# A change to a kernel

A Trainium2 kernel in raw Bass. Each change is traced through the code before it is run; then its result is given, and at the end why.

## The inputs

From the reference program:

~~~python
kernel_name = 'mk_xattn_ffn_d2_seqx_r4_080c63'
~~~

The reference program's inputs, by name, type and shape:

~~~text
x: float32 [16, 128, 512]
ctx_2048: float32 [16, 128, 512]
mask_BxS2_bk0: bool [16, 128]
mask_Bx1xSxS_fk0: float32 [16, 1, 128, 128]
L0_ffn_w_gate: float32 [2048, 512]
L0_ffn_w_up: float32 [2048, 512]
L0_ffn_w_down: float32 [512, 2048]
L1_xattn_Wq: float32 [512, 512]
L1_xattn_Wk: float32 [512, 512]
L1_xattn_Wv: float32 [512, 512]
L1_xattn_Wo: float32 [512, 512]
L1_xattn_gate: float32 [1, 32, 1, 1]
L1_ffn_gate_w: float32 [12, 512]
L1_ffn_w1: float32 [12, 64, 512]
L1_ffn_w2: float32 [12, 512, 64]
L1_ffn_w3: float32 [12, 64, 512]
~~~

## The kernel

This version passes the check below. Parts that the changes do not touch are left out, as marked.

~~~python
from contextlib import ExitStack
import numpy as np
import concourse.bass as bass
from concourse import mybir
ALU = mybir.AluOpType
ACT = mybir.ActivationFunctionType
F32 = mybir.dt.float32
F16 = mybir.dt.float16
BF16 = mybir.dt.bfloat16
U8 = mybir.dt.uint8
AX = mybir.AxisListType.X
P = 128
B = 16
D = 512
KT = D // P
F = 2048
FC = F // 512
FT = F // P
WN = 4
WCH = D * F // P // WN
H = 32
HD = D // H
NG = 16
E = 12
EF = 64
EH = E * EF
HALF = EH // 2
ET = EH // P
TOPK = 2
CAP = int(np.ceil(B * P / E * 1.25))
# ... lines 31 to 44 stand in the diff
        return t[:, bass.ds(self.at(1), 1)]
def wait(eng, sem, value):
    if not (isinstance(value, int) and value <= 0):
# ... lines 48 to 54 stand in the diff
        step(at, sum(t >= s for s in stages)) if stages else step(at)
    pairs = (B - lag - 1) // 2
    last = lag + 1 + 2 * pairs
    for t in range(lag + 1):
# ... lines 59 to 64 stand in the diff
    for t in range(last, B + lag):
        staged(t, static(t))
class Link:
    def __init__(self, eng, sem, per=0):
        self.eng, self.sem, self.per, self.n, self.b = eng, sem, per, 0, None
    def start(self, b):
        assert self.n in (0, self.per), (self.sem, self.n)
        self.b, self.n = b, 0
    def __call__(self, ins):
        self.n += 1
        ins.then_inc(self.sem, 1)
        self.eng.wait_ge(self.sem, self.n if self.b is None else self.b.at(self.per, self.n))
def bc(ap, shape):
    return ap.broadcast_to(shape)
def build(nc, x_in, ctx_in, ctxT_in, mmask_in, amaskT, wg_in, wu_in, wd_in, wq_in, wk_in, wv_in, wo_in,
          hgate_in, gw_in, w1_in, w3_in, w2_in, rope_in, out):
    with ExitStack() as ctx:
        def sb(name, shape, dt=F32, at=ctx):
            return at.enter_context(nc.sbuf_tensor(name, shape, dt))
        used_sems = []
        def sem(name):
            used_sems.append(nc.alloc_semaphore(name=name))
            return used_sems[-1]
        bank = [ctx.enter_context(nc.psum_tensor(f"bank{i}", [P, 512], F32)) for i in range(8)]
# ... lines 89 to 91 left out
        ident_f = sb("ident_f", [P, P])
        ident_h = sb("ident_h", [P, P], F16)
        ident_b = sb("ident_b", [P, P], BF16)
        stats = sb("stats", [P, B, 6])
        mean = sb("mean", [P, B])
        var = sb("var", [P, B])
        rstd = sb("rstd", [P, B])
# ... lines 99 to 103 left out
        def finish_stats(eng, link):
            link(eng.tensor_tensor(t16[0][:], stats[:, :, 1], stats[:, :, 4], ALU.add))
            link(eng.tensor_scalar(mean[:], t16[0][:], 0.5, None, ALU.mult))
            link(eng.tensor_tensor(t16[1][:], stats[:, :, 1], stats[:, :, 4], ALU.subtract))
            link(eng.tensor_tensor(t16[2][:], t16[1][:], t16[1][:], ALU.mult))
            link(eng.tensor_tensor(t16[0][:], stats[:, :, 2], stats[:, :, 5], ALU.add))
            link(eng.tensor_scalar(t16[0][:], t16[0][:], 1.0 / D, None, ALU.mult))
            link(eng.scalar_tensor_tensor(var[:], t16[2][:], 0.25, t16[0][:], ALU.mult, ALU.add))
            return eng.tensor_scalar(vare[:], var[:], LN_EPS, None, ALU.add)
        attn_w = sb("attn_w", [P, 4, 2, KT, D], F16)
        wmean = sb("wmean", [P, 3])
        tern_at = ExitStack()
        tern = [sb(n, [P, KT, F], BF16, tern_at) for n in ("wg_t", "wu_t")] + [sb("wd_t", [P, FT, D], BF16, tern_at)]
# ... lines 117 to 127 left out
        with ExitStack() as part:
# ... lines 129 to 169 left out
            block = part.enter_context(nc.Block())
            @block.sync
            def _(sp):
                sp.dma_start(mask_words[:],
                             mmask_in.rearrange("b m -> (b m)").partition_broadcast(P)).then_inc(mask_loaded, 16)
                def step(at):
                    if b := at(0):
                        settle(sp, root_set)
                        wait(sp, p1_stats, b.at(1, -1))
                        n = bass.ds(b.at(1), 1)
                        sp.dma_start(b.of(x), x_in[n, :, :].rearrange("a p d -> (a p) d")).then_inc(x_loaded[b.p], 16)
                        settle(sp, root_set)
                        wait(sp, p1_scores, b.at(1, -1))
                        sp.dma_start(ctxT[b.p][:], ctxT_in[n, :, :].rearrange("a (k p) m -> p (a k) m", p=P))\
                            .then_inc(ctxT_loaded[b.p], 16)
                    if b := at(1):
                        settle(sp, root_set)
                        wait(sp, p1_read, b.at(1, -1))
                        sp.dma_start(ctxn[b.p][:], ctx_in[bass.ds(b.at(1), 1), :, :].rearrange("a p d -> (a p) d"))\
                            .then_inc(ctxn_loaded[b.p], 16)
                run_steps(sp, 1, step)
            @block.scalar
            def _(act):
                def step(at, stage):
# ... lines 194 to 204 left out
                    if b := at(2):
                        act.wait_ge(p1_prT, b.at(1, 1))
                        wait(act, p1_read, b.at(1, -1))
                        nc.scalar.activation(prT[b.p][:], bank[4 + b.p][:, 0:P], ACT.Copy).then_inc(p1_prTs, 1)
# ... lines 209 to 212 left out
                    if (b := at(0)) and stage:
# ... lines 214 to 217 left out
                        nc.scalar.activation(scrap, raw[m][:, bass.ds(b.at(WCH, -WCH * WN * stage), WCH)], ACT.Abs,
                                             accum_out=wsum[:, m, bass.ds(n, 1)]).then_inc(w_abs, 1)
# ... lines 220 to 227 left out
            def _(pool):
                nc.gpsimd.memset(root[:], -0.5).then_inc(root_set, 1)
                nc.gpsimd.memset(ones, 1.0).then_inc(w_ones, 1)
                pool.wait_ge(root_set, 1)
                for n, t in enumerate((ident_f, ident_h, ident_b)):
                    nc.gpsimd.memset(t[:], 0.0).then_inc(ident_zero, 1)
                    pool.wait_ge(ident_zero, n + 1)
                    nc.gpsimd.affine_select(out=t[:], in_=t[:], compare_op=ALU.not_equal, fill=1.0, base=0,
                                            pattern=[[-1, P]], channel_multiplier=1).then_inc(ident_ready, 1)
                def step(at):
                    if b := at(0):
                        pool.wait_ge(p1_stats, b.at(1, 1))
                        wait(pool, p1_xn, b.at(1, -1))
                        nc.gpsimd.tensor_tensor(rs[b.p][:], ve[b.p][:], root[:, 0:1], ALU.pow)\
                            .then_inc(p1_rstd, 1)
                run_steps(pool, 0, step)
            @block.vector
            def _(dve):
# ... lines 246 to 250 left out
                def step(at):
                    if b := at(2):
# ... lines 253 to 257 left out
                        nc.vector.tensor_reduce(nmx[b.p][:], sm[b.p][:], AX, ALU.max, negate=True).then_inc(p1_max, 1)
                    if b := at(1):
                        dve.wait_ge(p1_rstd, b.at(1, 1))
                        wait(dve, p1_xT, b.at(1, -1))
                        nc.vector.tensor_scalar(xn[b.p][:], b.of(x), mv[b.p][:, 0:1], rs[b.p][:, 0:1],
                                                ALU.subtract, ALU.mult).then_inc(p1_xn, 1)
# ... lines 264 to 306 left out
            def _(pe):
                pe.wait_ge(ident_ready, 3)
                pe.wait_ge(w_ones, 1)
                def step(at):
                    if b := at(1):
                        pe.wait_ge(p1_xn, b.at(1, 1))
                        wait(pe, p1_xTs, b.at(1, -1))
                        for k in range(KT):
                            ins = nc.tensor.transpose(bank[b.p][:, k * P:(k + 1) * P], xn[b.p][:, k * P:(k + 1) * P],
# ... lines 316 to 321 left out
                    if b := at(1):
# ... lines 323 to 325 left out
                        for k in range(KT):
                            ins = nc.tensor.matmul(bank[2 + b.p][:, 0:P], xnT[b.p][:, k, :], ctxT[b.p][:, k, :],
# ... lines 328 to 340 left out
        with ExitStack() as part:
# ... lines 342 to 394 left out
            BT, BG, BU, BH, BD = 0, (1, 2), (3, 4), (5, 6), 7
            @block.sync
            def _(sp):
                for m, w in enumerate((wq_in, wk_in, wv_in, wo_in)):
                    if m >= 2:
                        sp.wait_ge(aw_split, m - 1)
                    sp.dma_start(aw[m % 2][:].rearrange("p (k n) -> p k n", k=KT),
                                 w.rearrange("(k p) n -> p k n", p=P)).then_inc(aw_loaded[m % 2], 16)
# ... lines 403 to 420 left out
                def step(at):
                    if b := at(0):
                        rms(b)
                        if b.i is None and b.off < 4:
                            split(b.off)
# ... lines 426 to 499 left out
                def hidden(b, c):
                    s = slice(c * 512, (c + 1) * 512)
                    dve.wait_ge(silu_done, b.at(FC, c + 1))
                    dve.wait_ge(up_done, b.at(FC, c + 1))
                    nc.vector.tensor_tensor(h[b.p][:, s], sg[c % 2][:], bank[BU[c % 2]][:], ALU.mult)\
                        .then_inc(h_done, 1)
                    dve.wait_ge(h_done, b.at(FC, c + 1))
                    nc.vector.tensor_reduce(am4[b.p][:, c:c + 1], h[b.p][:, s], AX, ALU.max,
                                            apply_absolute_value=True).then_inc(amax_done, 1)
# ... lines 509 to 598 left out
                def step(at):
                    if b := at(1):
                        gate_up(b)
                    if b := at(0):
                        transpose_x(b)
                    if b := at(3):
                        down(b)
                    if b := at(2):
                        transpose_h(b)
                run_steps(pe, 3, step)
        tern_at.close()
        moe_raw = sb("moe_raw", [P, 3, KT * EH])
        with ExitStack() as part:
# ... lines 612 to 646 left out
            BS, BP, BO, BGEN = (0, 1), (2, 3), (4, 5), (6, 7)
# ... lines 648 to 653 left out
                def step(at):
                    if b := at(0):
                        settle(sp, vaug_set)
                        wait(sp, ctx_split, b.at(1, -1))
                        n = bass.ds(b.at(1), 1)
                        sp.dma_start(ctxf[b.p][:], ctxT_in[n, :, :].rearrange("a (k p) m -> p (a k) m", p=P))\
                            .then_inc(s_in[b.p], 16)
                        settle(sp, vaug_set)
                        wait(sp, s_free, b.at(8, -8))
                        sp.dma_start(amask[b.p][:], amaskT[n, :, :].rearrange("a q k -> (a q) k"))\
                            .then_inc(s_in[b.p], 16)
                        if b.i is None and b.off == 1:
                            for j, (w, kt) in enumerate(((w1_in, KT), (w3_in, KT), (w2_in, ET))):
                                sp.dma_start(moe_raw[:, j, :].rearrange("p (k n) -> p k n", k=kt),
                                             w.rearrange("(k p) n -> p k n", p=P)).then_inc(moe_loaded, 16)
                run_steps(sp, 1, step)
            @block.gpsimd
            def _(pool):
# ... lines 672 to 698 left out
                def subtract(b, n):
# ... lines 700 to 703 left out
                def step(at):
                    b0, b1 = at(0), at(1)
                    if b0:
                        split_ctx(b0)
                        lr.start(b0)
                    for n in range(10):
                        if b1 and n < 8:
                            subtract(b1, n)
                        if b0 and 4 <= n < 7:
                            rotate(b0, 0, n - 4, q_out, (q_hi, q_lo), q_rot)
                        if b0 and n >= 7:
                            rotate(b0, 1, n - 7, k_out, (k_hi, k_lo), k_rot)
                run_steps(pool, 2, step)
            @block.scalar
            def _(act):
# ... lines 719 to 746 left out
                def high(b, j, src, arrived, turned, done):
                    act.wait_ge(arrived, b.at(1, 1))
                    wait(act, turned, b.at(2))
                    dst = stack[j][:, :, 0:2, :] if j == 0 else stack[j][:, :, 0:4:2, :]
# ... lines 751 to 801 left out
            def _(dve):
# ... lines 803 to 818 left out
                def adapter_max(b, n):
# ... lines 820 to 825 left out
                    nc.vector.tensor_tensor(sm4[i][:], s, bc(mx4[i][:].rearrange("p (h a) -> p h a", a=1), [P, 4, P]),
                                            ALU.subtract).then_inc(sub_dve, 1)
                def norm(b, c):
# ... lines 829 to 834 left out
                    if c < 2:
                        wait(dve, otr_done, b.at(1))
                        nc.vector.tensor_tensor(o[:, hs, :], g[:, :, 0:HD], rzb, ALU.mult).then_inc(norm_done, 1)
                    else:
                        ln(nc.vector.tensor_tensor(rz16[:], rz16[:], tg[:, hs], ALU.mult))
                        ln(nc.vector.tensor_tensor(oad[:], g[:, :, 0:HD], rzb, ALU.mult))
                        nc.vector.tensor_tensor(o[:, hs, :], o[:, hs, :], oad[:], ALU.add).then_inc(norm_done, 1)
                def low(b, j, src, hi, turned, done):
                    dve.wait_ge(hi, b.at(1, 1))
# ... lines 844 to 846 left out
                    nc.vector.tensor_tensor(bot, bc(src.rearrange("p h (a d) -> p h a d", a=1), [P, H, 2, HD]), top,
                                            ALU.subtract).then_inc(done, 1)
                def copy_stack(b, j, turned):
                    dve.wait_ge(turned, b.at(2, 2))
                    wait(dve, s_done, b.at(NG, -NG))
                    nc.vector.tensor_copy(stT[b.p][j][:, 8:16, :].rearrange("p k t -> p (k t)"),
                                          bank16(BGEN[1], F16)).then_inc(st_dve, 1)
                def step(at):
# ... lines 855 to 857 left out
                    for n in range(NG):
                        if n == 0 and b0:
                            wait(dve, xT_done, b0.at(1))
                            nc.vector.tensor_scalar(lnx[:], b0.of(x), b0.col(mean), b0.col(rstd),
                                                    ALU.subtract, ALU.mult).then_inc(ln_done, 1)
# ... lines 863 to 884 left out
                        if n == 11 and b2:
                            dve.wait_ge(wo_done, b2.at(1, 1))
                            nc.vector.tensor_tensor(b2.of(x), bank[BGEN[0]][:], b2.of(x), ALU.add).then_inc(p3_x, 1)
                        if 12 <= n < 15 and b0:
                            copy_stack(b0, n - 12, (tq_done, tk_done, ta_done)[n - 12])
                        if n == 15 and b2:
                            dve.wait_ge(p3_x, b2.at(1, 1))
                            nc.vector.bn_stats(b2.of(stats), b2.of(x)).then_inc(p3_done, 1)
                run_steps(dve, 2, step)
            @block.tensor
            def _(pe):
                pe.wait_ge(vaug_set, 8)
                def project(g, parts, m, done):
                    hi, lo = parts
                    whi, wlo = attn_w[:, m, 0], attn_w[:, m, 1]
                    for k in range(KT):
                        nc.tensor.matmul(bank[g][:], hi[:, k, :], whi[:, k, :], start=(k == 0), stop=False)
                        nc.tensor.matmul(bank[g][:], hi[:, k, :], wlo[:, k, :], start=False, stop=False)
                        ins = nc.tensor.matmul(bank[g][:], lo[:, k, :], whi[:, k, :], start=False, stop=(k == KT - 1))
                    ins.then_inc(done, 1)
                def scores(b, n):
                    u, e = n % 8 // 2, n % 2
                    rows = slice(64 * e, 64 * e + 64)
# ... lines 908 to 916 left out
                    for j in range(4):
                        ins = nc.tensor.matmul(bank[BS[e]][:, j * P:(j + 1) * P], stT[b.p][0][rows, 4 * u + j, :],
                                               stT[b.p][1 if n < 8 else 2][rows, 4 * u + j, :], start=True, stop=True)
                    ins.then_inc(s_done, 1)
                def turn_probs(b, n):
                    pe.wait_ge(exp_done, b.at(NG, n + 1))
                    wait(pe, t_out, b.at(NG, n - 1))
                    for j in range(4):
                        ins = nc.tensor.transpose(bank[BP[n % 2]][:, j * P:(j + 1) * P], sm4[n % 4][:, j, :], ident_f[:])
                    ins.then_inc(t_done, 1)
                def read_values(b, n):
# ... lines 928 to 934 left out
                    for j in range(4):
                        ins = nc.tensor.matmul(bank[BO[c % 2]][32 * j:32 * j + 32, g * P:(g + 1) * P],
                                               vaug[b.p][n // 8][:, 4 * (n % 8) + j, :], pT[n % 2][:, j, :],
                                               start=True, stop=True)
                    ins.then_inc(pv_done, 1)
                def turn_back(b, c, g):
                    pe.wait_ge(o_out, b.at(4, c + 1))
                    for i in range(4):
                        ins = nc.tensor.transpose(bank[g][:, i * P:(i + 1) * P], oT[:, c, i * P:(i + 1) * P], ident_f[:])
                    ins.then_inc(bt_done, 1)
                def turn_stack(b, j, hi, lo, turned):
                    pe.wait_ge(hi, b.at(1, 1))
                    pe.wait_ge(lo, b.at(1, 1))
                    flat = stack[j][:].rearrange("p h s d -> p (h s d)")
                    for half in range(2):
                        if j == 0 and half:
                            pe.wait_ge(av_out, b.at(1, 1))
                        for k in range(8):
                            ins = nc.tensor.transpose(bank16(BGEN[half], F16)[:, k * P:(k + 1) * P],
                                                      flat[:, (8 * half + k) * P:(8 * half + k + 1) * P], ident_h[:])
                        ins.then_inc(turned, 1)
                def general(at, n):
                    b0, b1, b2 = at(0), at(1), at(2)
                    g0, g1 = BGEN
                    if n == 1 and b0:
                        pe.wait_ge(ln_done, b0.at(1, 1))
                        wait(pe, st_dve, b0.at(3))
                        for k in range(KT):
                            ins = nc.tensor.transpose(bank[g1][:, k * P:(k + 1) * P], lnx[:, k * P:(k + 1) * P], ident_f[:])
                        ins.then_inc(xT_done, 1)
# ... lines 965 to 986 left out
                    if n == 8 and b2:
                        pe.wait_ge(norm_done, b2.at(4, 4))
                        for k in range(KT):
                            ins = nc.tensor.transpose(bank[g0][:, k * P:(k + 1) * P],
                                                      o[:].rearrange("p h d -> p (h d)")[:, k * P:(k + 1) * P], ident_f[:])
                        ins.then_inc(otr_done, 1)
# ... lines 993 to 1007 left out
                        pe.wait_ge(st_dve, b0.at(3, 1))
                        turn_stack(b0, 1, k_hi, k_lo, tk_done)
                    if n == 14 and b0:
                        pe.wait_ge(st_act, b0.at(3, 2))
                        pe.wait_ge(st_dve, b0.at(3, 2))
                        turn_stack(b0, 2, ak_hi, ak_lo, ta_done)
                def step(at):
                    for n in range(NG):
                        if b := at(1):
                            scores(b, n)
                        general(at, n)
                        b, m = group(at, n, 2)
                        if b:
                            turn_probs(b, m)
                        b, m = group(at, n, 3)
                        if b:
                            read_values(b, m)
                run_steps(pe, 2, step)
        used_sems.remove(moe_loaded)
# ... lines 1027 to 1083 stand in the diff
                finish_stats(nc.vector, link).then_inc(p4_var, 1)
                dve.wait_ge(gw_loaded, 16)
# ... lines 1086 to 1167 stand in the diff
            block = part.enter_context(nc.Block())
# ... lines 1169 to 1198 stand in the diff
                        wait(act, y_done, b.at(1, -1))
                        hi = hTp[b.p][0][:].rearrange("p k t -> p (k t)")
                        nc.scalar.activation(hi[:, 0:CUT], bank[2 * b.p][:], ACT.Copy)
                        nc.scalar.activation(hi[:, CUT:EH], bank[2 * b.p + 1][:, 0:EH - CUT], ACT.Copy).then_inc(h_hi, 1)
# ... lines 1203 to 1268 stand in the diff
                        wait(pe, h_lo, b.at(1, -1))
                        for k in range(ET):
                            dst = bank[2 * b.p + k // 4][:, (k % 4) * P:(k % 4 + 1) * P]
                            ins = nc.tensor.transpose(dst, hw[b.p][:, k * P:(k + 1) * P], ident_f[:])
# ... lines 1273 to 1279 stand in the diff
                            nc.tensor.matmul(bank[4 + b.p][:], hi[:, k, :], w2p[:, 0, k, :], start=(k == 0), stop=False)
                            nc.tensor.matmul(bank[4 + b.p][:], hi[:, k, :], w2p[:, 1, k, :], start=False, stop=False)
                            ins = nc.tensor.matmul(bank[4 + b.p][:], lo[:, k, :], w2p[:, 0, k, :], start=False,
                                                   stop=(k == ET - 1))
                        ins.then_inc(y_done, 1)
                run_steps(pe, 1, step)
def rope_tables():
    inv = 1.0 / 10000.0 ** (np.arange(0, HD, 2, dtype=np.float32) / HD)
    freqs = np.outer(np.arange(P, dtype=np.float32), inv)
    emb = np.concatenate([freqs, freqs], -1)
    cos, sin = np.cos(emb), np.sin(emb)
    sin[:, :HD // 2] *= -1
    scale = np.float32(HD ** -0.5)
    iota = np.broadcast_to(np.arange(E), (P, E))
    return np.concatenate([cos * scale, sin * scale, cos, sin, iota], -1).astype(np.float32)
def stack_order():
    order = np.empty(H, np.int64)
    for head in range(H):
        n, j = divmod(head, 4)
        order[2 * (4 * (n // 2) + j) + n % 2] = head
    return (order[:, None] * HD + np.arange(HD)).ravel()
def kernel(**inputs):
# ... lines 1302 to 1305 left out
    arrays = {
# ... lines 1307 to 1320 left out
        "w1": a["L1_ffn_w1"].reshape(EH, D).T,
        "w3": a["L1_ffn_w3"].reshape(EH, D).T,
        "w2": a["L1_ffn_w2"].transpose(0, 2, 1).reshape(EH, D),
# ... lines 1324 to 1333 left out
~~~

## The check

Each version is built for the chip and then run in the instruction-level simulator with its race detector on. The run must end, and the outputs must be finite and agree with the reference within bounds. A version can fail by a data race, a semaphore race, a deadlock, NaN or inf, wrong values, a read of memory that it has not written, or a refusal by the build. The simulator fills memory that was never written with NaN and refuses most reads of bytes that still belong to an earlier tile.

## Change 1, to the kernel above

~~~diff
--- before.py
+++ after.py
@@ -31,14 +31,16 @@
 MAGIC = 1.5 * 2.0 ** 23
 LN_EPS, RMS_EPS, Q_EPS = 1e-5, 1e-6, 1e-5
 class Batch:
-    def __init__(self, i, off):
-        self.i, self.off, self.p = i, off, off % 2
+    def __init__(self, i, off, stride=2):
+        self.i, self.off, self.p, self.stride = i, off, off % 2, stride
     def at(self, per, more=0):
         n = per * self.off + more
-        return n if self.i is None else self.i * (2 * per) + n
+        return n if self.i is None else self.i * (self.stride * per) + n
     def turn(self, per, more=0):
         n = per * (self.off // 2) + more
-        return n if self.i is None else self.i * per + n
+        return n if self.i is None else self.i * (self.stride // 2 * per) + n
+    def pair(self):
+        return [Batch(self.i, 2 * self.off + v, 2 * self.stride) for v in range(2)]
     def of(self, t):
         return t[:, bass.ds(self.at(1), 1), :].rearrange("p a n -> p (a n)")
     def col(self, t):
@@ -48,7 +50,7 @@
         eng.wait_ge(sem, value)
 def settle(eng, sem):
     eng.wait_ge(sem, 1)
-def run_steps(eng, lag, step, stages=()):
+def run_steps(eng, lag, step, stages=(), between=None):
     def static(t):
         return lambda k: Batch(None, t - k) if 0 <= t - k < B else None
     def staged(t, at):
@@ -59,6 +61,8 @@
         staged(t, static(t))
     starts = [lag + 1] + [s for s in stages if lag + 1 < s < last]
     for first, end in zip(starts, starts[1:] + [last]):
+        if between and first in stages:
+            between(stages.index(first) + 1)
         with eng.Fori(0, (end - first) // 2) as i:
             for u in range(2):
                 staged(first, lambda k, u=u: Batch(i, first + u - k))
@@ -1027,57 +1031,99 @@
         nc.clear_and_free_semaphores(used_sems)
         used_sems = [moe_loaded]
         nc.all_engine_barrier()
+        xT4 = attn_w[:].rearrange("p m s k n -> p (m s k n)").rearrange("p (b j c) -> p b j c", b=B, j=2)
         w2p = sb("w2p", [P, 2, ET, D], F16)
         hid = sb("hid", [P, B, EH])
-        logits = sb("logits", [P, B, E])
-        moe_link = sem("moe_link")
+        wt = sb("wt", [P, B, E])
+        w2_split = sem("w2_split")
         with ExitStack() as part:
             w13 = sb("w13", [P, 2, 2, KT, EH], F16, part)
             gwf = sb("gwf", [P, KT, E], F32, part)
             gwp = sb("gwp", [P, 2, KT, E], F16, part)
             l4x = [sb(f"l4x{i}", [P, D], F32, part) for i in range(2)]
-            xT4 = [[sb(f"xT4_{i}_{j}", [P, KT, P], F16, part) for j in range(2)] for i in range(2)]
             za = [sb(f"za{i}", [P, HALF], F32, part) for i in range(2)]
             z = [sb(f"z{i}", [P, EH], F32, part) for i in range(2)]
+            def r3(name):
+                return sb(name, [P, B, E], F32, part)
+            logits, eq, lg2 = r3("logits"), r3("eq"), r3("lg2")
+            iota = sb("iota", [P, E], F32, part)
+            oh = sb("oh", [P, TOPK, B, E], F32, part)
+            ohb = sb("ohb", [P, TOPK, B, E], BF16, part)
+            COUNTS = TOPK * B * E
+            pos = moe_raw[:, 0, 0:COUNTS].rearrange("p (s e) -> p s e", e=E)
+            tot, cum = (moe_raw[:, 0, n * COUNTS:(n + 1) * COUNTS].rearrange("p (e s) -> p e s", e=E) for n in (1, 2))
+            cand = moe_raw[:, 0, 3 * COUNTS:3 * COUNTS + B * E].rearrange("p (b e) -> p b e", e=E)
+            m = [sb(f"m{i}", [P, B], F32, part) for i in range(4)]
+            rw = [sb(f"rw{i}", [P, B], F32, part) for i in range(3)]
+            tri = sb("tri", [P, P], BF16, part)
+            one = sb("one", [P, P], BF16, part)
+            segs = sb("segs", [P, E, TOPK * B], F32, part)
             gw_loaded, w_high, w_low, p4_link, p4_var, p4_rstd, gw_high, gw_split = (
                 sem(n) for n in ("gw_loaded", "w_high", "w_low", "p4_link", "p4_var", "p4_rstd", "gw_high", "gw_split"))
             p4_xn, p4_xT, p4_hi, p4_lo, lg_done, lg_out, a_done, b_done, a_out, z_done, hid_done = (
                 sem(n) for n in ("p4_xn", "p4_xT", "p4_hi", "p4_lo", "lg_done", "lg_out", "a_done", "b_done",
                                  "a_out", "z_done", "hid_done"))
+            iota_loaded, tri_zero, tri_ready, segs_zero, segs_ready, rt_link, rt_diff, rt_exp, rt_oh, rt_tot = (
+                sem(n) for n in ("iota_loaded", "tri_zero", "tri_ready", "segs_zero", "segs_ready", "rt_link", "rt_diff",
+                                 "rt_exp", "rt_oh", "rt_tot"))
             block = part.enter_context(nc.Block())
+            STAGES = (B // 2, B // 2 + 2, B // 2 + 4, B // 2 + 6)
+            BLG, BA, BB, BTRI, BONE = 2, (3, 4), (5, 6), 0, 7
             def w_part(j, hl):
                 t = w13[:, j, hl] if j < 2 else w2p[:, hl]
                 return t.rearrange("p k n -> p (k n)")
+            def rows(b, j):
+                return xT4[:, bass.ds(b.at(1), 1), j, :].rearrange("p a n -> p (a n)")
             @block.sync
             def _(sp):
                 sp.dma_start(gwf[:], gw_in.rearrange("(k p) e -> p k e", p=P)).then_inc(gw_loaded, 16)
+                sp.dma_start(iota[:], rope_in[:, 4 * HD:4 * HD + E]).then_inc(iota_loaded, 16)
             @block.gpsimd
             def _(pool):
+                pool.wait_ge(moe_loaded, 48)
+                nc.gpsimd.tensor_copy(w_part(1, 0), moe_raw[:, 1, :]).then_inc(w_high, 1)
                 pool.wait_ge(p4_var, 1)
                 nc.gpsimd.tensor_tensor(rstd[:], vare[:], root[:], ALU.pow).then_inc(p4_rstd, 1)
-                pool.wait_ge(moe_loaded, 48)
-                nc.gpsimd.tensor_copy(w_part(2, 0), moe_raw[:, 2, :]).then_inc(moe_link, 1)
-                pool.wait_ge(moe_link, 1)
-                nc.gpsimd.tensor_tensor(w_part(2, 1), moe_raw[:, 2, :], w_part(2, 0), ALU.subtract).then_inc(moe_link, 1)
+                nc.gpsimd.memset(one[:], 1.0).then_inc(tri_zero, 1)
+                nc.gpsimd.memset(tri[:], 1.0).then_inc(tri_zero, 1)
+                pool.wait_ge(tri_zero, 2)
+                nc.gpsimd.affine_select(out=tri[:], in_=tri[:], compare_op=ALU.is_gt, fill=0.0, base=0,
+                                        pattern=[[1, P]], channel_multiplier=-1).then_inc(tri_ready, 1)
+                nc.gpsimd.memset(segs[:], 1.0).then_inc(segs_zero, 1)
+                pool.wait_ge(segs_zero, 1)
+                nc.gpsimd.memset(segs[:, :, 0:1], 0.0).then_inc(segs_ready, 1)
+                nc.gpsimd.tensor_copy(w_part(2, 0), moe_raw[:, 2, :]).then_inc(w2_split, 1)
+                pool.wait_ge(w2_split, 1)
+                nc.gpsimd.tensor_tensor(w_part(2, 1), moe_raw[:, 2, :], w_part(2, 0), ALU.subtract).then_inc(w2_split, 1)
             @block.scalar
             def _(act):
                 act.wait_ge(moe_loaded, 48)
-                for j in range(2):
-                    nc.scalar.activation(w_part(j, 0), moe_raw[:, j, :], ACT.Copy).then_inc(w_high, 1)
-                def step(at):
-                    if b := at(1):
-                        act.wait_ge(p4_xT, b.at(1, 1))
-                        wait(act, b_done, b.at(2, -2))
-                        nc.scalar.activation(xT4[b.p][0][:].rearrange("p k t -> p (k t)"), bank[b.p][:], ACT.Copy)\
-                            .then_inc(p4_hi, 1)
-                    if b := at(2):
-                        for i in range(2):
-                            act.wait_ge(a_done, b.at(2, i + 1))
-                            wait(act, z_done, b.at(2, i - 1))
-                            nc.scalar.activation(za[i][:], bank[3 + i][:, 0:HALF], ACT.Copy).then_inc(a_out, 1)
+                nc.scalar.activation(w_part(0, 0), moe_raw[:, 0, :], ACT.Copy).then_inc(w_high, 1)
+                def z_half(b, i):
+                    act.wait_ge(a_done, b.at(2, i + 1))
+                    wait(act, z_done, b.at(2, i - 1))
+                    nc.scalar.activation(za[i][:], bank[BA[i]][:, 0:HALF], ACT.Copy).then_inc(a_out, 1)
+                def step(at, stage):
+                    if b := at(1):
+                        z_half(b, 0)
+                    if (b := at(0)) and stage == 0:
+                        for c in b.pair():
+                            act.wait_ge(p4_xT, c.at(1, 1))
+                            nc.scalar.activation(rows(c, 0), bank[c.p][:], ACT.Copy).then_inc(p4_hi, 1)
+                    if b := at(1):
+                        z_half(b, 1)
                         act.wait_ge(z_done, b.at(2, 2))
                         nc.scalar.activation(b.of(hid), z[b.p][:], ACT.Silu).then_inc(hid_done, 1)
-                run_steps(act, 2, step)
+                    if (b := at(0)) and stage == 0:
+                        for c in b.pair():
+                            act.wait_ge(lg_done, c.at(1, 1))
+                            nc.scalar.activation(c.of(logits), bank[BLG][:, c.p * P:c.p * P + E], ACT.Copy)\
+                                .then_inc(lg_out, 1)
+                def between(stage):
+                    if stage == 4:
+                        act.wait_ge(rt_diff, 1)
+                        nc.scalar.activation(rw[1][:], rw[0][:], ACT.Exp).then_inc(rt_exp, 1)
+                run_steps(act, 1, step, STAGES, between)
             @block.vector
             def _(dve):
                 link = Link(dve, p4_link)
@@ -1086,82 +1132,129 @@
                 nc.vector.tensor_copy(gwp[:, 0], gwf[:]).then_inc(gw_high, 1)
                 dve.wait_ge(gw_high, 1)
                 nc.vector.tensor_tensor(gwp[:, 1], gwf[:], gwp[:, 0], ALU.subtract).then_inc(gw_split, 1)
-                for j in range(2):
-                    dve.wait_ge(w_high, j + 1)
-                    nc.vector.tensor_tensor(w_part(j, 1), moe_raw[:, j, :], w_part(j, 0), ALU.subtract)\
-                        .then_inc(w_low, 1)
                 dve.wait_ge(p4_rstd, 1)
-                def step(at):
-                    if b := at(0):
-                        wait(dve, p4_xT, b.at(1, -1))
-                        nc.vector.tensor_scalar(l4x[b.p][:], b.of(x), b.col(mean), b.col(rstd),
-                                                ALU.subtract, ALU.mult).then_inc(p4_xn, 1)
-                    if b := at(1):
-                        dve.wait_ge(p4_hi, b.at(1, 1))
-                        nc.vector.tensor_tensor(xT4[b.p][1][:].rearrange("p k t -> p (k t)"), bank[b.p][:],
-                                                xT4[b.p][0][:].rearrange("p k t -> p (k t)"), ALU.subtract)\
-                            .then_inc(p4_lo, 1)
-                    if b := at(2):
-                        dve.wait_ge(lg_done, b.at(1, 1))
-                        nc.vector.tensor_copy(b.of(logits), bank[2][:, 0:E]).then_inc(lg_out, 1)
+                def z_half(b, i):
+                    if i == 0:
                         wait(dve, hid_done, b.at(1, -1))
-                        for i in range(2):
-                            dve.wait_ge(a_out, b.at(2, i + 1))
-                            dve.wait_ge(b_done, b.at(2, i + 1))
-                            nc.vector.tensor_tensor(z[b.p][:, i * HALF:(i + 1) * HALF], za[i][:],
-                                                    bank[5 + i][:, 0:HALF], ALU.mult).then_inc(z_done, 1)
-                run_steps(dve, 2, step)
+                    dve.wait_ge(a_out, b.at(2, i + 1))
+                    dve.wait_ge(b_done, b.at(2, i + 1))
+                    nc.vector.tensor_tensor(z[b.p][:, i * HALF:(i + 1) * HALF], za[i][:],
+                                            bank[BB[i]][:, 0:HALF], ALU.mult).then_inc(z_done, 1)
+                def step(at, stage):
+                    if (b := at(0)) and stage == 0:
+                        for c in b.pair():
+                            wait(dve, p4_xT, c.at(1, -1))
+                            nc.vector.tensor_scalar(l4x[c.p][:], c.of(x), c.col(mean), c.col(rstd),
+                                                    ALU.subtract, ALU.mult).then_inc(p4_xn, 1)
+                    if (b := at(0)) and b.i is None and b.off == 0:
+                        dve.wait_ge(w_high, 2)
+                        for j in range(2):
+                            nc.vector.tensor_tensor(w_part(j, 1), moe_raw[:, j, :], w_part(j, 0), ALU.subtract)\
+                                .then_inc(w_low, 1)
+                    if b := at(1):
+                        z_half(b, 0)
+                    if (b := at(0)) and stage == 0:
+                        for c in b.pair():
+                            dve.wait_ge(p4_hi, c.at(1, 1))
+                            nc.vector.tensor_tensor(rows(c, 1), bank[c.p][:], rows(c, 0), ALU.subtract)\
+                                .then_inc(p4_lo, 1)
+                    if b := at(1):
+                        z_half(b, 1)
+                rlink = Link(dve, rt_link)
+                v = nc.vector
+                def over_e(t):
+                    return bc(t.rearrange("p (b a) -> p b a", a=1), [P, B, E])
+                def largest(s):
+                    src = logits if s == 0 else lg2
+                    rlink(v.tensor_reduce(m[s][:], src[:], AX, ALU.max))
+                    rlink(v.tensor_tensor(eq[:], src[:], over_e(m[s][:]), ALU.is_equal))
+                    rlink(v.scalar_tensor_tensor(cand, eq[:], -100.0,
+                                                 bc(iota[:].rearrange("p (a e) -> p a e", a=1), [P, B, E]),
+                                                 ALU.mult, ALU.add))
+                    rlink(v.tensor_reduce(m[2][:], cand, AX, ALU.min))
+                    rlink(v.tensor_tensor(oh[:, s], cand, over_e(m[2][:]), ALU.is_equal))
+                def between(stage):
+                    if stage == 2:
+                        dve.wait_ge(lg_out, B)
+                        dve.wait_ge(iota_loaded, 16)
+                        largest(0)
+                        rlink(v.scalar_tensor_tensor(lg2[:], oh[:, 0], -3e38, logits[:], ALU.mult, ALU.add))
+                    elif stage == 3:
+                        largest(1)
+                        v.tensor_copy(ohb[:], oh[:]).then_inc(rt_oh, 1)
+                        v.tensor_tensor(rw[0][:], m[1][:], m[0][:], ALU.subtract).then_inc(rt_diff, 1)
+                    elif stage == 4:
+                        dve.wait_ge(rt_tot, 2)
+                        dve.wait_ge(segs_ready, 1)
+                        rlink(v.tensor_copy(tot, bank[BONE][:, 0:COUNTS].rearrange("p (s e) -> p e s", e=E)))
+                        rlink(v.tensor_tensor_scan(cum.rearrange("p e s -> p (e s)"),
+                                                   segs[:].rearrange("p e s -> p (e s)"),
+                                                   tot.rearrange("p e s -> p (e s)"), 0.0, ALU.mult, ALU.add))
+                        rlink(v.tensor_tensor(cum, cum, tot, ALU.subtract))
+                        rlink(v.tensor_tensor(pos, bank[BTRI][:, 0:COUNTS].rearrange("p (s e) -> p s e", e=E),
+                                              cum.rearrange("p e s -> p s e"), ALU.add))
+                        rlink(v.scalar_tensor_tensor(pos, pos, float(CAP), oh[:].rearrange("p s b e -> p (s b) e"),
+                                                     ALU.is_lt, ALU.mult))
+                run_steps(dve, 1, step, STAGES, between)
+                dve.wait_ge(rt_exp, 1)
+                rlink(v.tensor_scalar(m[2][:], rw[1][:], 1.0, None, ALU.add))
+                rlink(v.reciprocal(m[3][:], m[2][:]))
+                rlink(v.tensor_tensor(rw[2][:], rw[1][:], m[3][:], ALU.mult))
+                rlink(v.tensor_tensor(wt[:], pos[:, 0:B, :], over_e(m[3][:]), ALU.mult))
+                rlink(v.tensor_tensor(eq[:], pos[:, B:2 * B, :], over_e(rw[2][:]), ALU.mult))
+                v.tensor_tensor(wt[:], wt[:], eq[:], ALU.add)
             @block.tensor
             def _(pe):
-                pe.wait_ge(gw_split, 1)
-                pe.wait_ge(w_low, 2)
-                def product(dst, parts, whi, wlo, done):
-                    hi, lo = parts
+                def product(dst, b, whi, wlo, done):
+                    hi, lo = (rows(b, j).rearrange("p (k t) -> p k t", k=KT) for j in range(2))
                     for k in range(KT):
                         nc.tensor.matmul(dst, hi[:, k, :], whi[:, k], start=(k == 0), stop=False)
                         nc.tensor.matmul(dst, hi[:, k, :], wlo[:, k], start=False, stop=False)
                         ins = nc.tensor.matmul(dst, lo[:, k, :], whi[:, k], start=False, stop=(k == KT - 1))
                     ins.then_inc(done, 1)
-                def step(at):
-                    if b := at(1):
-                        pe.wait_ge(p4_xn, b.at(1, 1))
-                        wait(pe, p4_lo, b.at(1, -1))
-                        for k in range(KT):
-                            ins = nc.tensor.transpose(bank[b.p][:, k * P:(k + 1) * P], l4x[b.p][:, k * P:(k + 1) * P],
-                                                      ident_f[:])
-                        ins.then_inc(p4_xT, 1)
-                    if b := at(2):
+                def hidden(b, i):
+                    s = slice(i * HALF, (i + 1) * HALF)
+                    if b.i is None and b.off == 0:
+                        pe.wait_ge(w_low, 2)
+                    if i == 0:
                         pe.wait_ge(p4_lo, b.at(1, 1))
-                        wait(pe, lg_out, b.at(1))
-                        product(bank[2][:, 0:E], xT4[b.p], gwp[:, 0], gwp[:, 1], lg_done)
-                        for i in range(2):
-                            s = slice(i * HALF, (i + 1) * HALF)
-                            wait(pe, a_out, b.at(2, i - 1))
-                            product(bank[3 + i][:, 0:HALF], xT4[b.p], w13[:, 0, 0, :, s], w13[:, 0, 1, :, s], a_done)
-                            wait(pe, z_done, b.at(2, i - 1))
-                            product(bank[5 + i][:, 0:HALF], xT4[b.p], w13[:, 1, 0, :, s], w13[:, 1, 1, :, s], b_done)
-                run_steps(pe, 2, step)
+                    wait(pe, a_out, b.at(2, i - 1))
+                    product(bank[BA[i]][:, 0:HALF], b, w13[:, 0, 0, :, s], w13[:, 0, 1, :, s], a_done)
+                    wait(pe, z_done, b.at(2, i - 1))
+                    product(bank[BB[i]][:, 0:HALF], b, w13[:, 1, 0, :, s], w13[:, 1, 1, :, s], b_done)
+                def step(at, stage):
+                    if b := at(1):
+                        hidden(b, 0)
+                    if (b := at(0)) and stage == 0:
+                        for c in b.pair():
+                            pe.wait_ge(p4_xn, c.at(1, 1))
+                            wait(pe, p4_lo, c.at(1, -1))
+                            for k in range(KT):
+                                ins = nc.tensor.transpose(bank[c.p][:, k * P:(k + 1) * P],
+                                                          l4x[c.p][:, k * P:(k + 1) * P], ident_f[:])
+                            ins.then_inc(p4_xT, 1)
+                    if b := at(1):
+                        hidden(b, 1)
+                    if (b := at(0)) and stage == 0:
+                        if b.i is None and b.off == 0:
+                            pe.wait_ge(gw_split, 1)
+                        for c in b.pair():
+                            pe.wait_ge(p4_lo, c.at(1, 1))
+                            wait(pe, lg_out, c.at(1, -1))
+                            product(bank[BLG][:, c.p * P:c.p * P + E], c, gwp[:, 0], gwp[:, 1], lg_done)
+                def between(stage):
+                    if stage == 4:
+                        pe.wait_ge(rt_oh, 1)
+                        pe.wait_ge(tri_ready, 1)
+                        pe.wait_ge(p4_lo, B)
+                        flat = ohb[:].rearrange("p s b e -> p (s b e)")
+                        nc.tensor.matmul(bank[BTRI][:, 0:COUNTS], tri[:], flat, start=True, stop=True).then_inc(rt_tot, 1)
+                        nc.tensor.matmul(bank[BONE][:, 0:COUNTS], one[:], flat, start=True, stop=True).then_inc(rt_tot, 1)
+                run_steps(pe, 1, step, STAGES, between)
         with ExitStack() as part:
-            def r3(name, n=E, dt=F32):
-                return sb(name, [P, B, n], dt, part)
-            iota = sb("iota", [P, E], F32, part)
-            eq, cand, lg2, oh = r3("eq"), r3("cand"), r3("lg2"), sb("oh", [P, TOPK, B, E], F32, part)
-            ohb = sb("ohb", [P, TOPK, B, E], BF16, part)
-            pos = sb("pos", [P, TOPK * B, E], F32, part)
-            m = [sb(f"m{i}", [P, B], F32, part) for i in range(4)]
-            rw = [sb(f"rw{i}", [P, B], F32, part) for i in range(3)]
-            tri = sb("tri", [P, P], BF16, part)
-            one = sb("one", [P, P], BF16, part)
-            segs = sb("segs", [P, E, TOPK * B], F32, part)
-            tot = sb("tot", [P, E, TOPK * B], F32, part)
-            cum = sb("cum", [P, E, TOPK * B], F32, part)
-            wt = r3("wt")
             hw = [sb(f"hw{i}", [P, EH], F32, part) for i in range(2)]
             hTp = [[sb(f"hTp{i}_{j}", [P, ET, P], F16, part) for j in range(2)] for i in range(2)]
             res = [sb(f"res{i}", [P, D], F32, part) for i in range(2)]
-            iota_loaded, tri_zero, tri_ready, segs_zero, segs_ready, rt_link, rt_diff, rt_exp, rt_oh, rt_tot = (
-                sem(n) for n in ("iota_loaded", "tri_zero", "tri_ready", "segs_zero", "segs_ready", "rt_link", "rt_diff",
-                                 "rt_exp", "rt_oh", "rt_tot"))
             hw_done, hT_done, h_hi, h_lo, y_done, res_done = (
                 sem(n) for n in ("hw_done", "hT_done", "h_hi", "h_lo", "y_done", "res_done"))
             stored = [sem(f"stored{i}") for i in range(2)]
@@ -1169,30 +1262,17 @@
             CUT = 4 * P
             @block.sync
             def _(sp):
-                sp.dma_start(iota[:], rope_in[:, 4 * HD:4 * HD + E]).then_inc(iota_loaded, 16)
                 def step(at):
                     if b := at(0):
-                        settle(sp, tri_ready)
+                        settle(sp, w2_split)
                         sp.wait_ge(res_done, b.at(1, 1))
                         sp.dma_start(out[bass.ds(b.at(1), 1), :, :].rearrange("a p d -> (a p) d"), res[b.p][:])\
                             .then_inc(stored[b.p], 16)
                 run_steps(sp, 1, step)
                 for i in range(2):
                     sp.wait_ge(stored[i], 16 * (B // 2))
-            @block.gpsimd
-            def _(pool):
-                nc.gpsimd.memset(one[:], 1.0).then_inc(tri_zero, 1)
-                nc.gpsimd.memset(tri[:], 1.0).then_inc(tri_zero, 1)
-                pool.wait_ge(tri_zero, 2)
-                nc.gpsimd.affine_select(out=tri[:], in_=tri[:], compare_op=ALU.is_gt, fill=0.0, base=0,
-                                        pattern=[[1, P]], channel_multiplier=-1).then_inc(tri_ready, 1)
-                nc.gpsimd.memset(segs[:], 1.0).then_inc(segs_zero, 1)
-                pool.wait_ge(segs_zero, 1)
-                nc.gpsimd.memset(segs[:, :, 0:1], 0.0).then_inc(segs_ready, 1)
             @block.scalar
             def _(act):
-                act.wait_ge(rt_diff, 1)
-                nc.scalar.activation(rw[1][:], rw[0][:], ACT.Exp).then_inc(rt_exp, 1)
                 def step(at):
                     if b := at(0):
                         act.wait_ge(hT_done, b.at(1, 1))
@@ -1203,66 +1283,26 @@
                 run_steps(act, 1, step)
             @block.vector
             def _(dve):
-                link = Link(dve, rt_link)
-                v = nc.vector
-                def over_e(t):
-                    return bc(t.rearrange("p (b a) -> p b a", a=1), [P, B, E])
-                dve.wait_ge(iota_loaded, 16)
-                for s in range(TOPK):
-                    src = logits if s == 0 else lg2
-                    link(v.tensor_reduce(m[s][:], src[:], AX, ALU.max))
-                    link(v.tensor_tensor(eq[:], src[:], over_e(m[s][:]), ALU.is_equal))
-                    link(v.scalar_tensor_tensor(cand[:], eq[:], -100.0,
-                                                bc(iota[:].rearrange("p (a e) -> p a e", a=1), [P, B, E]),
-                                                ALU.mult, ALU.add))
-                    link(v.tensor_reduce(m[2][:], cand[:], AX, ALU.min))
-                    link(v.tensor_tensor(oh[:, s], cand[:], over_e(m[2][:]), ALU.is_equal))
-                    if s == 0:
-                        link(v.scalar_tensor_tensor(lg2[:], oh[:, 0], -3e38, logits[:], ALU.mult, ALU.add))
-                v.tensor_copy(ohb[:], oh[:]).then_inc(rt_oh, 1)
-                v.tensor_tensor(rw[0][:], m[1][:], m[0][:], ALU.subtract).then_inc(rt_diff, 1)
-                dve.wait_ge(rt_exp, 1)
-                link(v.tensor_scalar(m[2][:], rw[1][:], 1.0, None, ALU.add))
-                link(v.reciprocal(m[3][:], m[2][:]))
-                link(v.tensor_tensor(rw[2][:], rw[1][:], m[3][:], ALU.mult))
-                dve.wait_ge(rt_tot, 2)
-                dve.wait_ge(segs_ready, 1)
-                link(v.tensor_copy(tot[:], bank[7][:, 0:TOPK * B * E].rearrange("p (s e) -> p e s", e=E)))
-                link(v.tensor_tensor_scan(cum[:].rearrange("p e s -> p (e s)"), segs[:].rearrange("p e s -> p (e s)"),
-                                          tot[:].rearrange("p e s -> p (e s)"), 0.0, ALU.mult, ALU.add))
-                link(v.tensor_tensor(cum[:], cum[:], tot[:], ALU.subtract))
-                link(v.tensor_tensor(pos[:], bank[6][:, 0:TOPK * B * E].rearrange("p (s e) -> p s e", e=E),
-                                     cum[:].rearrange("p e s -> p s e"), ALU.add))
-                link(v.scalar_tensor_tensor(pos[:], pos[:], float(CAP), oh[:].rearrange("p s b e -> p (s b) e"),
-                                            ALU.is_lt, ALU.mult))
-                link(v.tensor_tensor(wt[:], pos[:, 0:B, :], over_e(m[3][:]), ALU.mult))
-                link(v.tensor_tensor(eq[:], pos[:, B:2 * B, :], over_e(rw[2][:]), ALU.mult))
-                link(v.tensor_tensor(wt[:], wt[:], eq[:], ALU.add))
                 def step(at):
                     if b := at(0):
                         wait(dve, hT_done, b.at(1, -1))
-                        v.tensor_tensor(hw[b.p][:].rearrange("p (e f) -> p e f", e=E),
+                        nc.vector.tensor_tensor(hw[b.p][:].rearrange("p (e f) -> p e f", e=E),
                                         hid[:, bass.ds(b.at(1), 1), :].rearrange("p a (e f) -> p (a e) f", e=E),
                                         bc(wt[:, bass.ds(b.at(1), 1), :].rearrange("p a (e f) -> p (a e) f", f=1),
                                            [P, E, EF]), ALU.mult).then_inc(hw_done, 1)
                     if b := at(2):
                         dve.wait_ge(y_done, b.at(1, 1))
                         wait(dve, stored[b.p], b.turn(16))
-                        v.tensor_tensor(res[b.p][:], bank[4 + b.p][:], b.of(x), ALU.add).then_inc(res_done, 1)
+                        nc.vector.tensor_tensor(res[b.p][:], bank[4 + b.p][:], b.of(x), ALU.add).then_inc(res_done, 1)
                     if b := at(0):
                         dve.wait_ge(h_hi, b.at(1, 1))
                         hi, lo = (hTp[b.p][j][:].rearrange("p k t -> p (k t)") for j in range(2))
-                        v.tensor_tensor(lo[:, 0:CUT], bank[2 * b.p][:], hi[:, 0:CUT], ALU.subtract)
-                        v.tensor_tensor(lo[:, CUT:EH], bank[2 * b.p + 1][:, 0:EH - CUT], hi[:, CUT:EH], ALU.subtract)\
+                        nc.vector.tensor_tensor(lo[:, 0:CUT], bank[2 * b.p][:], hi[:, 0:CUT], ALU.subtract)
+                        nc.vector.tensor_tensor(lo[:, CUT:EH], bank[2 * b.p + 1][:, 0:EH - CUT], hi[:, CUT:EH], ALU.subtract)\
                             .then_inc(h_lo, 1)
                 run_steps(dve, 2, step)
             @block.tensor
             def _(pe):
-                pe.wait_ge(rt_oh, 1)
-                pe.wait_ge(tri_ready, 1)
-                flat = ohb[:].rearrange("p s b e -> p (s b e)")
-                nc.tensor.matmul(bank[6][:, 0:TOPK * B * E], tri[:], flat, start=True, stop=True).then_inc(rt_tot, 1)
-                nc.tensor.matmul(bank[7][:, 0:TOPK * B * E], one[:], flat, start=True, stop=True).then_inc(rt_tot, 1)
                 def step(at):
                     if b := at(0):
                         pe.wait_ge(hw_done, b.at(1, 1))
@@ -1273,7 +1313,7 @@
                         ins.then_inc(hT_done, 1)
                     if b := at(1):
                         pe.wait_ge(h_lo, b.at(1, 1))
-                        pe.wait_ge(moe_link, 2)
+                        pe.wait_ge(w2_split, 2)
                         wait(pe, res_done, b.at(1, -1))
                         hi, lo = hTp[b.p]
                         for k in range(ET):
~~~

### Trace

1. Hunks in order.
 - `Batch` gains `stride` and `pair()`. `run_steps` gains `between`.
 - `xT4` becomes a view of `attn_w`. `wt` and `w2_split` replace `logits` and `moe_link` at the outer level.
 - The routing tiles move into the first part. `pos`, `tot`, `cum` and `cand` become views of `moe_raw[:, 0]`.
 - Banks: 0/1 transposes, `BLG` 2, `BA` 3/4, `BB` 5/6, `BTRI` 0, `BONE` 7.
 - Pool takes `w_part(1, 0)`, `one`, `tri`, `segs` and the w2 split.
 - ACT, DVE and PE get staged steps. Logits evacuation moves from DVE to ACT.
 - The second block loses its routing and waits on `w2_split`.

2. Loop arithmetic. With lag 1, `pairs` = 14 // 2 = 7 and `last` = 16. `starts` = [2, 8, 10, 12, 14], so the Foris make 3, 1, 1, 1, 1 trips, and t = 0, 1 and 16 are static. `between` runs with 1, 2, 3, 4 before t = 8, 10, 12, 14. In stage 0 a loop batch has index 2i + off. `pair()` gives off 2·off + v with stride 4, so 4i + 2·off + v, which is twice the index plus v. Parity is v. Pairs cover 0..15 over t = 0..7.

3. Does `xT4` fit and is it free? `attn_w` holds 4·2·4·512 = 16384 halves and the view needs 16·2·512 = 16384. Its phase 3 readers stand before `nc.all_engine_barrier()`. Each `rows(c, j)` is written once, so no later reuse arises.

4. Space. Taking x as [P, B, D] F32 and the small vectors for the unseen declarations, the outer tiles are x 32768, identities 1024, small vectors about 908, `attn_w` 32768, `moe_raw` 36864, `w2p` 12288, `hid` 49152 and `wt` 768: about 166540. The part adds `w13` 24576, gate weights 384, `l4x` 4096, `za` 3072, `z` 6144, three r3 tiles 2304, `iota` 48, `oh` 1536, `ohb` 768, `m` and `rw` 448, `tri` and `one` 512, `segs` 1536: 45424. The sum is about 211964 against about 208 KiB. That leaves about 1 KiB. Some declarations are left out, so the total is not certain, but the printed lines fit.

5. Are the `moe_raw[:, 0]` views overwritten too early? `cand` is first written in `between(2)`. ACT's read of slot 0 increments `w_high`, and DVE waits `w_high` 2, whose two increments come from ACT and Pool; only both together reach 2. DVE's own read increments `w_low`, PE waits `w_low` 2 before hidden(0), and DVE later waits `b_done`. The order is closed by that chain. Slot 2, used by Pool for w2, is untouched.

6. Deadlock test, t = 0. DVE writes l4x for c = 0, 1 with `p4_xT` waits of -1 and 0, both skipped. PE transposes both into banks 0 and 1, ACT copies both, DVE subtracts both, and PE makes logits after `p4_lo` 1, 2. At t = 5, b = 4: PE's hidden(4, 0) needs `a_out` 7 and `z_done` 7, both from b = 3. ACT then needs `a_done` 9, DVE needs `a_out` 9 and `b_done` 9. Transposes for c = 10, 11 need `p4_lo` 9 and 10, from t = 4. Nothing waits on a later item. At t = 16 only b = 15 runs, with the same counts from b = 14.

7. Routing. `between(2)` on DVE waits `lg_out` 16, reached at t = 7. `largest` links each dependent instruction. `rt_oh` and `rt_diff` come before t = 12; PE and ACT use them before t = 14. PE waits `p4_lo` 16 before writing bank 0, after both readers of the last transpose. `one` is covered through `tri_zero` 2, then `tri_ready`. DVE's `rt_tot` 2 is met by PE before t = 14, and PE needs only earlier z values. No cycle.

8. Last `wt` add has no increment, and block 2 reads `wt` at once. Is it ordered? In the passing code, block 2's SP starts the `iota` DMA with no wait, into space that the first part had just released. That points to a drain at the block boundary, whose code is not printed. The risk is small.

9. Bank 2, the pair of logits. PE, for c in the pair:
 `pe.wait_ge(p4_lo, c.at(1, 1))`, `wait(pe, lg_out, c.at(1, -1))`, then product into `bank[BLG][:, c.p * P:c.p * P + E]`. ACT: `act.wait_ge(lg_done, c.at(1, 1))`, then a Copy from the same columns.
 With c = 0 the columns are 0..11, with c = 1 they are 128..139. Both lie in one 2 KiB bank, over all 128 partitions.

10. What orders ACT's read for c = 0 against PE's write for c = 1? PE's wait is `lg_out` ≥ 0, skipped. PE needs only `p4_lo` 2, which DVE gives independently of ACT's logits copy. Once `lg_done` is 1, ACT reads bank 2 while PE issues twelve matmuls into bank 2. For c = 10 and 11: PE's wait for 11 is `lg_out` ≥ 10, meaning 0..9 copied; the copy of 10 is still free to run. For c = 12 the wait is 11, while the copy of 11 may be in flight. Every neighbouring pair has this.

11. Do disjoint columns close it? The Trainium skill's PSUM page says that a TensorE write and a ScalarE read on one bank and quadrant at once collide even at disjoint columns, with wrong data for the reader. Before the change, `wait(pe, lg_out, b.at(1))` demanded that the previous copy be finished. The relaxed count removes that order. The `start` of c = 1 clears bits in the bank, but c = 0's group is complete by then, so sums are unharmed; the collision is the fault.

12. Other banks: BA[i] and BB[i] are whole banks with `a_out` and `z_done` at 2b + i - 1, which covers the previous reader of that bank. Banks 0 and 1 wait on `p4_lo` of c - 2. Bank 7 is untouched before stage 4. These hold.

13. Weighing. Counts, aliases and the stage order hold; space is tight but seems to fit. The one unclosed place is bank 2, where ACT reads one parity's columns while PE writes the other's, first met at t = 0 or soon after. The forecast is a PSUM bank conflict, with the remaining doubt being that a check by bytes alone would let disjoint columns through.

Verdict before the run: it fails with a data race (chance of passing: 42 in 100).

### Result

The version failed with a data race.

~~~text
PsumBankConflict: PSUM bank conflict (core 0): PE WRITE(bank2) and the earlier Activation READ(bank2) both use PSUM bank 2, partitions 0-31, and nothing orders them: the earlier instruction is Activation instruction #1056 and engine PE is only synchronized with Activation instructions through #1055.
Prior Instruction I-7680 : ACT Activation wait:S[lg_done]>=1 out=[dt.float32@logits_set:[[192, 128], [1, 12]]] in=[dt.float32@bank2_set:[[512, 128], [1, 12]], 0, 1, 0] func=ActivationFunctionType.Copy  update:S[lg_out]++1
Current Instruction I-8286 :  PE Matmult wait:S[p4_lo]>=2 out=[dt.float32@bank2_set+128:[[512, 128], [1, 12]]] in=[dt.float16@gwp_set:[[96, 128], [1, 12]], dt.float16@attn_w_set+1024:[[16384, 128], [1, 128]]] start_tensor_calc=True stop_tensor_calc=False tile_size=(128, 128) tile_position=(0, 0) 
~~~

## Trying a fix

Step 10 found it. PE Matmult I-8286, whose wait is `p4_lo` >= 2, is the logits product of c = 1 at columns from 128. Activation I-7680, on `lg_done` >= 1, copies c = 0. Requiring `lg_out` >= c restores the order in bank 2.

~~~diff
--- before.py
+++ after.py
@@ -1241,5 +1241,5 @@
                         for c in b.pair():
                             pe.wait_ge(p4_lo, c.at(1, 1))
-                            wait(pe, lg_out, c.at(1, -1))
+                            wait(pe, lg_out, c.at(1))
                             product(bank[BLG][:, c.p * P:c.p * P + E], c, gwp[:, 0], gwp[:, 1], lg_done)
                 def between(stage):
~~~

Before the product of c, `lg_out` must now reach c, so every earlier ACT copy has left bank 2. No cycle appears: ACT reaches that copy after `z_done` for both halves of b, whose products PE issued earlier, and then needs only `lg_done` c + 1. The other banks already wait for their last readers. The remaining doubt is a hidden fault, chiefly the final `wt` addition without an increment, ordered only by the block's end. Chance of passing: 87 in 100.

The patched version passed the check.

The run confirms that requiring `lg_out` at c orders ACT's copies before PE's next logits product and deadlocks nothing; the patched version was not run on a chip. The try gives one count wrongly: the copy that the product of c waits for is the copy of c - 1, which needs `lg_done` at c. The count c + 1 belongs to the copy of c, and a product that waited for that copy would wait for itself. The patch cures the fault. It gives up the relaxed count, and with it the overlap of an odd item's product with the copy before it. Another place to mend is the bank choice: bank 7 is idle until stage 4.

## Why change 1 failed

The rule that decides the case is that of the Trainium skill's PSUM page: two engines must not use one PSUM bank and 32-partition quadrant at once, whatever the columns. The earlier kernel also kept its logits in one bank, but `wait(pe, lg_out, b.at(1))` required every previous evacuation before the next product.

On a chip, overlapping accesses would raise `PSUM_COLLISION` and could corrupt the read, by that page; not run there.

The trace in hindsight. Steps 9 to 11 decided it, and their deciding points hold: the shared bank, the skipped wait for item 1, and the rule on columns. Recounted: waits of 0, 10 and 11 for items 1, 11 and 12, and twelve matmuls per product, all as the trace has them.

Step 10 is false where it says that the copy of 11 may be in flight at item 12 and that every neighbouring pair has the fault. PE's `p4_lo` at 13 follows `p4_hi` at 13, which ACT issues in order after its logits copies of items 10 and 11, so only the second item of each pair is exposed.

The space sum recounts to 211964 bytes, but step 4 rests on left-out declarations, and step 8 on unprinted block-boundary code. The layout and the block boundary stand unchanged in the patched version, so its pass settles them for the check. The order in steps 5 to 7 also stands there, with the one `lg_out` wait made stronger.

To carry over. When a change puts two alternating slots in different columns of one PSUM bank and relaxes the producer's wait by one item, check the other engine's read per bank and quadrant, not per column.
